# Rearranging the high/low split of the low-rank factors across partition groups, plus prologue load order

A Trainium2 kernel in raw Bass, reviewed for correctness before it was run.

## The reference

~~~python
import numpy as np
import jax
import jax.numpy as jnp
def _softmax(x, axis=-1):
    return jax.nn.softmax(x, axis=axis)
def _gelu(x):
    return jax.nn.gelu(x, approximate=True)
def _silu(x):
    return jax.nn.silu(x)
def _sigmoid(x):
    return jax.nn.sigmoid(x)
def _layernorm(x, axis=-1, eps=1e-05):
    m = jnp.mean(x, axis=axis, keepdims=True)
    v = jnp.var(x, axis=axis, keepdims=True)
    return (x - m) / jnp.sqrt(v + eps)
def _scatter_add(tgt, idx, src, axis=0):
    return tgt.at[idx].add(src)
def _segment_sum(src, seg, n):
    return jax.ops.segment_sum(src, seg, n)
kernel_name = 'mk_cond_resid_d2_seqx_r2_60581c'
def setup_inputs(seed: int=0):
    np.random.seed(seed)
    _w = jnp.asarray
    def _rec_inputs():
        import jax
        import jax.numpy as jnp
        _rk = jax.random.key(seed)
        x = -7.109e-05 + 0.9999 * jax.random.normal(jax.random.fold_in(_rk, 1), (8, 512, 2048), jnp.float32)
        _lenS = 512 - jax.random.randint(jax.random.fold_in(_rk, 7), (8,), 0, max(1, 512 // 4) + 1, jnp.int32)
        _lenS2 = 512 - jax.random.randint(jax.random.fold_in(_rk, 8), (8,), 0, max(1, 512 // 4) + 1, jnp.int32)
        itok_B_4_50 = jax.random.randint(jax.random.fold_in(_rk, 11), (8,), 4, 51, jnp.int32)
        itok_B_0_23 = jax.random.randint(jax.random.fold_in(_rk, 12), (8,), 0, 24, jnp.int32)
        return (x, itok_B_4_50, itok_B_0_23)
    x, itok_B_4_50, itok_B_0_23 = _rec_inputs()
    def _L0_cond_setup():
        import jax, jax.numpy as jnp
        import numpy as np
        RANK = 16
        ALPHA = 16.0
        SCALING = ALPHA / RANK
        key = jax.random.key(seed)
        k1, k2, k3, k4 = jax.random.split(key, 4)
        batch, n_tok, d_in, d_out, n_adapters, rank = (8, 1024, 2048, 2048, 64, RANK)
        x = jax.random.normal(k1, (batch, n_tok, d_in), dtype=jnp.float32)
        A = jax.random.normal(k2, (n_adapters, d_out, rank), dtype=jnp.float32) * 0.02
        B = jax.random.normal(k3, (n_adapters, rank, d_in), dtype=jnp.float32)
        adapter_ids = jax.random.randint(k4, (batch,), 0, n_adapters, dtype=jnp.int32)
        return {'x': x, 'A': A, 'B': B, 'adapter_ids': adapter_ids}
    _L0_cond_all = _L0_cond_setup()
    _L0_cond_in = {k: v for k, v in _L0_cond_all.items() if k in ('A', 'B')}
    del _L0_cond_all
    def _L1_cond_setup():
        import jax, jax.numpy as jnp
        import numpy as np
        R = 16
        ALPHA = 32
        SCALING = ALPHA / R
        SLOTS = 32
        IN_F = 2048
        OUT_F = 2048
        B, T = (8, 512)
        key = jax.random.key(seed)
        k1, k2, k3, k4, k5, k6 = jax.random.split(key, 6)
        x = jax.random.normal(k1, (B, T, IN_F), dtype=jnp.float32)
        adapter_mapping = jax.random.randint(k2, (B,), 0, SLOTS, dtype=jnp.int32)
        W = jax.random.normal(k3, (OUT_F, IN_F), dtype=jnp.float32) * 0.02
        b = jax.random.normal(k4, (OUT_F,), dtype=jnp.float32) * 0.02
        lora_As = jax.random.normal(k5, (SLOTS, IN_F, R), dtype=jnp.float32) * 0.02
        lora_Bs = jax.random.normal(k6, (SLOTS, R, OUT_F), dtype=jnp.float32) * 0.02
        return {'x': x, 'adapter_mapping': adapter_mapping, 'W': W, 'b': b, 'lora_As': lora_As, 'lora_Bs': lora_Bs}
    _L1_cond_all = _L1_cond_setup()
    _L1_cond_in = {k: v for k, v in _L1_cond_all.items() if k in ('W', 'b', 'lora_As', 'lora_Bs')}
    del _L1_cond_all
    return {'x': x, 'itok_B_4_50': itok_B_4_50, 'itok_B_0_23': itok_B_0_23, 'L0_cond_A': _L0_cond_in['A'], 'L0_cond_B': _L0_cond_in['B'], 'L1_cond_W': _L1_cond_in['W'], 'L1_cond_b': _L1_cond_in['b'], 'L1_cond_lora_As': _L1_cond_in['lora_As'], 'L1_cond_lora_Bs': _L1_cond_in['lora_Bs']}
def reference(x, itok_B_4_50, itok_B_0_23, L0_cond_A, L0_cond_B, L1_cond_W, L1_cond_b, L1_cond_lora_As, L1_cond_lora_Bs):
    import jax
    import jax.numpy as jnp
    def _L0_cond_ref(x, A, B, adapter_ids):
        import jax, jax.numpy as jnp
        import numpy as np
        RANK = 16
        ALPHA = 16.0
        SCALING = ALPHA / RANK
        B_req = B[adapter_ids]
        A_req = A[adapter_ids]
        Bx = jnp.einsum('bni,bri->bnr', x, B_req)
        out = jnp.einsum('bnr,bor->bno', Bx, A_req)
        return out * SCALING
    def _L1_cond_ref(x, adapter_mapping, W, b, lora_As, lora_Bs):
        import jax, jax.numpy as jnp
        import numpy as np
        R = 16
        ALPHA = 32
        SCALING = ALPHA / R
        SLOTS = 32
        IN_F = 2048
        OUT_F = 2048
        B, T = (8, 512)
        base_out = jnp.einsum('bti,oi->bto', x, W) + b
        A = lora_As[adapter_mapping]
        Bm = lora_Bs[adapter_mapping]
        lora_h = jnp.einsum('bti,bir->btr', x, A)
        lora_out = jnp.einsum('btr,bro->bto', lora_h, Bm)
        return base_out + lora_out * SCALING
    x = x + _L0_cond_ref(x, L0_cond_A, L0_cond_B, itok_B_4_50)
    x = x + _L1_cond_ref(x, itok_B_0_23, L1_cond_W, L1_cond_b, L1_cond_lora_As, L1_cond_lora_Bs)
    return x
_drawn_inputs = setup_inputs
def setup_inputs(seed=0):
    import zlib
    import numpy as np
    out = dict(_drawn_inputs(seed))
    spreads = {}
    factors = {'L1_cond_b': 8.0}
    for name, (base, spread) in spreads.items():
        noise = np.random.default_rng([zlib.crc32(name.encode()), seed]).standard_normal(out[name].shape)
        drawn = base * np.exp(spread * noise) if base else spread * noise
        out[name] = jnp.asarray(drawn.astype(out[name].dtype))
    for name, factor in factors.items():
        out[name] = (out[name] * factor).astype(out[name].dtype)
    return out
~~~

## The kernel before

This version passed the check below.

~~~python
from contextlib import ExitStack
import concourse.bass as bass
from concourse import mybir
F32 = mybir.dt.float32
F32R = mybir.dt.float32r
I32 = mybir.dt.int32
ALU = mybir.AluOpType
ACT = mybir.ActivationFunctionType
P = 128
NB = 8
T = 512
D = 2048
C = D // P
R = 16
REP = P // R
Q = 4
QC = C // Q
SCALE1 = 32.0 / R
XG = 2
XSLOTS = 4
DMA = 16
X_PAIRS = 2
Y_PAIR = 3
PAIRS = C // 2
def build(nc, x, ids0, ids1, a0, a0_down, b0, w, bias, a1, b1, eye, copies_of, out):
    with ExitStack() as ctx:
        def sb(name, shape, dt):
            return ctx.enter_context(nc.sbuf_tensor(name, shape, dt))
        def bank(name):
            return ctx.enter_context(nc.psum_tensor(name, [P, T], F32))
        def sem(name):
            return ctx.enter_context(nc.semaphore(name))
        act_hi = [sb(f"act_hi{i}", [P, C, T], F32R) for i in range(2)]
        act_lo = [sb(f"act_lo{i}", [P, C, T], F32R) for i in range(2)]
        x_stage = sb("x_stage", [P, XSLOTS, XG, T], F32)
        y_sum = sb("y_sum", [P, 2, T], F32)
        w_raw = [sb(f"w_raw{i}", [P, C + 1, P], F32) for i in range(2)]
        w_hi = sb("w_hi", [P, C + 1, P], F32R)
        w_lo = sb("w_lo", [P, C, P], F32R)
        b0_raw = sb("b0_raw", [P, C, R], F32)
        a1_raw = sb("a1_raw", [P, C, R], F32)
        a0_raw = sb("a0_raw", [P, C, R], F32)
        down = sb("down", [P, C, 4, 2, R], F32R)
        cross = sb("cross", [P, 4, 2, R], F32R)
        cross_small = sb("cross_small", [R, R], F32)
        copier = sb("copier", [R, P], F32)
        up0_raw = sb("up0_raw", [P, D], F32)
        up0 = sb("up0", [P, 2, 2, P], F32R)
        identity_raw = y_sum[:, 0, 0:P]
        identity = sb("identity", [P, P], F32R)
        rank0 = sb("rank0", [P, T], F32R)
        rank1 = [sb(f"rank1_{i}", [P, T], F32R) for i in range(2)]
        out_stage = [sb(f"out_stage{i}", [P, T], F32) for i in range(2)]
        bias_sb = sb("bias_sb", [P, C], F32)
        ids_sb = sb("ids_sb", [1, 2, NB], I32)
        acc = [bank(f"acc{i}") for i in range(2)]
        up_ps = [bank(f"up_ps{i}") for i in range(4)]
        down_ps = bank("down_ps")
        cross_ps = bank("cross_ps")
        ids_loaded = sem("ids_loaded")
        bias_loaded = sem("bias_loaded")
        identity_loaded = sem("identity_loaded")
        w_loaded = [sem(f"w_loaded{i}") for i in range(2)]
        x_loaded = [sem(f"x_loaded{i}") for i in range(XSLOTS)]
        x_rest_loaded = [sem(f"x_rest_loaded{i}") for i in range(XSLOTS)]
        b0_loaded = sem("b0_loaded")
        a1_loaded = sem("a1_loaded")
        a0_loaded = sem("a0_loaded")
        up0_loaded = sem("up0_loaded")
        w_hi_ready = sem("w_hi_ready")
        w_ready = sem("w_ready")
        quarter_done = sem("quarter_done")
        out_part = sem("out_part")
        out_ready = sem("out_ready")
        out_stored = [sem(f"out_stored{i}") for i in range(2)]
        x_hi_ready = sem("x_hi_ready")
        x_ready = sem("x_ready")
        down_hi_ready = sem("down_hi_ready")
        down_ready = sem("down_ready")
        down_done = sem("down_done")
        cross_done = sem("cross_done")
        cross_read = sem("cross_read")
        copies_done = sem("copies_done")
        copier_loaded = sem("copier_loaded")
        cross_hi_ready = sem("cross_hi_ready")
        cross_ready = sem("cross_ready")
        cross_zeroed = sem("cross_zeroed")
        rank1_done = sem("rank1_done")
        rank0_hi_ready = sem("rank0_hi_ready")
        rank0_ready = sem("rank0_ready")
        rank1_hi_ready = sem("rank1_hi_ready")
        rank1_ready = sem("rank1_ready")
        up0_hi_ready = sem("up0_hi_ready")
        up0_ready = sem("up0_ready")
        up0_done = sem("up0_done")
        y_part = sem("y_part")
        y_sum_ready = sem("y_sum_ready")
        y_hi_ready = sem("y_hi_ready")
        y_ready = sem("y_ready")
        block = ctx.enter_context(nc.Block())
        def first_x_stage(g):
            if g < XSLOTS:
                return x_stage[:, g], x_loaded[g]
            g -= XSLOTS
            half = w_raw[g // 2][:, 0:C, :].rearrange("p (g i k) f -> p g i (k f)", g=2, i=XG)
            return half[:, g % 2], x_rest_loaded[g]
        def f32(ap):
            return ap.bitcast(F32)
        def batches(eng, batch):
            with eng.Fori(0, NB // 2 - 1) as i:
                batch(2 * i, 0, True)
                batch(2 * i + 1, 1, True)
            batch(NB - 2, 0, True)
            batch(NB - 1, 1, False)
        @block.sync
        def _(sp):
            def load_w(n, o, s, k, first=False):
                if not first:
                    sp.wait_ge(w_ready, Q * (2 * k + s - 1))
                sp.dma_start(w_raw[s][:, 0:C, :],
                             w[bass.ds(o, 1)].rearrange("u p c f -> (u p) c f")).then_inc(w_loaded[s], DMA)
                a = sp.value_load(ids_sb[0:1, 1, bass.ds(n, 1)], min_val=0, max_val=b1.shape[0] - 1)
                sp.dma_start(
                    w_raw[s][:, C, :],
                    b1[bass.ds(a, 1), bass.ds(o, 1)].rearrange("u v r f -> (u v) r f")
                    .broadcast_to([REP, R, P])).then_inc(w_loaded[s], DMA)
            def load_x(m, g, first=False):
                if not first:
                    sp.wait_ge(x_ready, C * m + XG * (g - XSLOTS + 1))
                dst, loaded = first_x_stage(g) if first else (x_stage[:, g % XSLOTS], x_loaded[g % XSLOTS])
                sp.dma_start(dst, x[bass.ds(m, 1), :, XG * g:XG * (g + 1)]
                             .rearrange("u p c t -> (u p) c t")).then_inc(loaded, DMA)
            def store(n, j, s):
                t = C * n + 2 * j + s
                sp.wait_ge(out_ready, t + 1)
                sp.dma_start(out[bass.ds(t, 1)].rearrange("u p t -> (u p) t"),
                             out_stage[s][:, :]).then_inc(out_stored[s], DMA)
            def adapter(layer, m, table):
                a = sp.value_load(ids_sb[0:1, layer, bass.ds(m, 1)], min_val=0, max_val=table.shape[0] - 1)
                return table[bass.ds(a, 1)]
            def load_down(m, first=False):
                source = adapter(0, m, b0)
                if not first:
                    sp.wait_ge(down_ready, m)
                sp.dma_start(b0_raw[:, :, :], source.rearrange("u p c r -> (u p) c r")).then_inc(b0_loaded, DMA)
                source = adapter(1, m, a1)
                if not first:
                    sp.wait_ge(cross_done, m)
                sp.dma_start(a1_raw[:, :, :], source.rearrange("u p c r -> (u p) c r")).then_inc(a1_loaded, DMA)
                source = adapter(0, m, a0_down)
                sp.dma_start(a0_raw[:, :, :], source.rearrange("u p c r -> (u p) c r")).then_inc(a0_loaded, DMA)
            def load_up0(m, first=False):
                source = adapter(0, m, a0)
                if not first:
                    sp.wait_ge(up0_ready, PAIRS * m)
                sp.dma_start(up0_raw[:, :], source.broadcast_to([REP, R, D]))\
                  .then_inc(up0_loaded, DMA)
            sp.dma_start(ids_sb[:, 0, :], ids0).then_inc(ids_loaded, DMA)
            sp.dma_start(ids_sb[:, 1, :], ids1).then_inc(ids_loaded, DMA)
            for g in range(3):
                load_x(0, g, first=True)
            sp.wait_ge(ids_loaded, 2 * DMA)
            load_down(0, first=True)
            for g in range(3, C // XG):
                load_x(0, g, first=True)
            load_up0(0, first=True)
            sp.dma_start(identity_raw, eye).then_inc(identity_loaded, DMA)
            sp.dma_start(copier[:, :], copies_of).then_inc(copier_loaded, DMA)
            sp.wait_ge(x_ready, 3 * C // 4)
            load_w(0, 0, 0, 0, first=True)
            sp.wait_ge(x_ready, C)
            load_w(0, 1, 1, 0, first=True)
            sp.dma_start(bias_sb[:, :], bias).then_inc(bias_loaded, DMA)
            for g in range(2):
                load_x(1, g)
            load_down(1)
            load_up0(1)
            def batch(n, par, ahead):
                m = n + 1
                def pair(j, x_groups=((), ()), fresh=False):
                    for s in range(2):
                        if not fresh:
                            load_w(n, 2 * (j + 1) + s, s, PAIRS * n + j + 1)
                        elif ahead:
                            load_w(m, s, s, PAIRS * m)
                        for g in x_groups[s]:
                            load_x(m, g)
                        store(n, j, s)
                if ahead:
                    pair(0, ((2, 3), (4, 5)))
                    pair(1, ((6, 7), ()))
                    with sp.Fori(2, PAIRS - 1) as j:
                        pair(j)
                else:
                    with sp.Fori(0, PAIRS - 1) as j:
                        pair(j)
                more = not isinstance(n, int)
                if more:
                    load_down(n + 2)
                    load_up0(n + 2)
                pair(PAIRS - 1, fresh=True)
                if more:
                    for g in range(2):
                        load_x(n + 2, g)
            for s in range(2):
                sp.sem_inc(out_stored[s], DMA)
            batches(sp, batch)
            for s in range(2):
                sp.wait_ge(out_stored[s], DMA * (NB * PAIRS + 1))
        @block.tensor
        def _(pe):
            def multiply_quarter(s, q, par):
                for c in range(QC * q, QC * (q + 1)):
                    pe.matmul(acc[s][:, :], w_hi[:, c, :], act_hi[par][:, c, :], start=(c == 0), stop=False)
                    pe.matmul(acc[s][:, :], w_hi[:, c, :], act_lo[par][:, c, :], start=False, stop=False)
                    mm = pe.matmul(acc[s][:, :], w_lo[:, c, :], act_hi[par][:, c, :],
                                   start=False, stop=(c == C - 1))
                mm.then_inc(quarter_done, 1)
            def step(n, o, s, par, between={}):
                t = C * n + o
                pe.wait_ge(out_part, t + 1)
                for q in range(Q):
                    pe.wait_ge(w_ready, Q * t + q + 1)
                    if q == Q - 1:
                        pe.wait_ge(rank1_ready, n + 1)
                        pe.matmul(acc[s][:, :], w_hi[:, C, :], rank1[par][:, :], start=False, stop=False)
                    multiply_quarter(s, q, par)
                    if q in between:
                        between[q]()
            def down_project(m, par):
                pe.wait_ge(down_ready, m + 1)
                for c in range(C):
                    if c % QC == 0:
                        pe.wait_ge(x_ready, C * m + c + QC)
                    weights = down[:, c, :, :, :].rearrange("p g h r -> p (g h r)")
                    pe.matmul(down_ps[:, :], weights, act_hi[par][:, c, :], start=(c == 0), stop=False)
                    mm = pe.matmul(down_ps[:, :], weights, act_lo[par][:, c, :], start=False, stop=(c == C - 1))
                mm.then_inc(down_done, 1)
                pe.wait_ge(a0_loaded, DMA * (m + 1))
                pe.wait_ge(a1_loaded, DMA * (m + 1))
                for c in range(C):
                    mm = pe.matmul(cross_ps[0:R, 0:R], a0_raw[:, c, :], a1_raw[:, c, :],
                                   start=(c == 0), stop=(c == C - 1))
                mm.then_inc(cross_done, 1)
            def copy_cross(m):
                pe.wait_ge(cross_read, m + 1)
                pe.matmul(cross_ps[:, 0:R], copier[:, :], cross_small[:, :], start=True, stop=True)\
                  .then_inc(copies_done, 1)
            def add_cross(m):
                pe.wait_ge(rank0_ready, m + 1)
                pe.wait_ge(cross_ready, m + 1)
                pe.matmul(down_ps[:, :], cross[:, :, :, :].rearrange("p g h r -> p (g h r)"), rank0[:, :],
                          start=False, stop=True, skip_group_check=True).then_inc(rank1_done, 1)
            def up_project(m, i, s):
                k = 2 * i + s
                pe.wait_ge(rank0_ready, m + 1)
                pe.wait_ge(up0_ready, PAIRS * m + k + 1)
                pe.wait_ge(y_part, C * m + 2 * (k - 1))
                for u in range(2):
                    pe.matmul(up_ps[2 * s + u][:, :], up0[:, s, u, :], rank0[:, :], start=True, stop=True)\
                      .then_inc(up0_done, 1)
            def first_up_project(k):
                pe.wait_ge(rank0_ready, 1)
                pe.wait_ge(up0_ready, k + 1)
                if k >= 2:
                    pe.wait_ge(y_ready, 2 * (k - 1))
                for u in range(2):
                    ps = up_ps[2 * (k % 2) + u]
                    pe.matmul(ps[:, :], up0[:, k % 2, u, :], rank0[:, :], start=True, stop=False)
                    pe.matmul(ps[:, :], identity[:, :], act_lo[0][:, 2 * k + u, :], start=False, stop=False)
                    pe.matmul(ps[:, :], identity[:, :], act_hi[0][:, 2 * k + u, :], start=False, stop=True)\
                      .then_inc(up0_done, 1)
            down_project(0, 0)
            first_up_project(0)
            pe.wait_ge(copier_loaded, DMA)
            copy_cross(0)
            first_up_project(1)
            add_cross(0)
            for q in range(Q):
                if q < Q - 1:
                    first_up_project(2 * q + 2)
                    first_up_project(2 * q + 3)
                pe.wait_ge(w_ready, q + 1)
                pe.wait_ge(y_ready, QC * (q + 1))
                if q == Q - 1:
                    pe.wait_ge(rank1_ready, 1)
                    pe.matmul(acc[0][:, :], w_hi[:, C, :], rank1[0][:, :], start=False, stop=False)
                multiply_quarter(0, q, 0)
            def batch(n, par, ahead, started=False):
                m = n + 1
                def pair(j, window=None):
                    for s in range(2):
                        up = {} if window is None else {1: lambda: up_project(m, window, s)}
                        step(n, 2 * j + s, s, par, up)
                if not ahead:
                    with pe.Fori(0, PAIRS) as j:
                        pair(j)
                    return
                if started:
                    step(n, 1, 1, par)
                    pair(1)
                else:
                    with pe.Fori(0, X_PAIRS) as j:
                        pair(j)
                step(n, 4, 0, par)
                down_project(m, 1 - par)
                step(n, 5, 1, par, {0: lambda: copy_cross(m), 1: lambda: add_cross(m)})
                with pe.Fori(0, PAIRS // 2) as i:
                    pair(Y_PAIR + i, window=i)
                pair(PAIRS - 1)
            batch(0, 0, True, started=True)
            batch(1, 1, True)
            with pe.Fori(1, NB // 2 - 1) as i:
                batch(2 * i, 0, True)
                batch(2 * i + 1, 1, True)
            batch(NB - 2, 0, True)
            batch(NB - 1, 1, False)
        @block.scalar
        def _(act):
            def split_w(q, s, k):
                if q == 0:
                    act.wait_ge(w_loaded[s], 2 * DMA * (k + 1))
                end = QC * (q + 1) + (q == Q - 1)
                act.activation(w_hi[:, QC * q:end, :], w_raw[s][:, QC * q:end, :], ACT.Copy)\
                   .then_inc(w_hi_ready, 1)
            def step(n, j, s, auxiliary=(), last=False):
                o = 2 * j + s
                t = C * n + o
                for q in range(Q):
                    if q < len(auxiliary) and auxiliary[q]:
                        auxiliary[q]()
                    if not last:
                        act.wait_ge(quarter_done, Q * t + q + 1)
                        split_w(q, 1 - s, PAIRS * n + j + s)
            def split_down(m, first=False):
                act.wait_ge(b0_loaded, DMA * (m + 1))
                act.wait_ge(a1_loaded, DMA * (m + 1))
                if not first:
                    act.wait_ge(down_done, m)
                for g in range(4):
                    ins = act.activation(down[:, :, g, 0, :], (b0_raw, a1_raw)[g // 2][:, :, :], ACT.Copy)
                ins.then_inc(down_hi_ready, 1)
            def split_x(c, source, loaded, k, par):
                act.wait_ge(loaded, DMA * (k + 1))
                act.activation(act_hi[par][:, bass.ds(c, 1), :].rearrange("p u t -> p (u t)"),
                               source, ACT.Copy).then_inc(x_hi_ready, 1)
            def split_rank0(m):
                act.wait_ge(down_done, m + 1)
                act.activation(rank0[0:P // 2, :], down_ps[0:P // 2, :], ACT.Copy).then_inc(rank0_hi_ready, 1)
            def read_cross(m):
                act.wait_ge(cross_done, m + 1)
                act.activation(cross_small[:, :], cross_ps[0:R, 0:R], ACT.Copy).then_inc(cross_read, 1)
            def split_cross(m, first=False):
                if first:
                    act.wait_ge(cross_zeroed, 1)
                act.wait_ge(copies_done, m + 1)
                act.activation(cross[:, 2:4, 0, :], cross_ps[:, 0:R].unsqueeze(1).broadcast_to([P, 2, R]),
                               ACT.Copy).then_inc(cross_hi_ready, 1)
            def split_rank1(m, par):
                act.wait_ge(rank1_done, m + 1)
                act.activation(rank1[par][P // 2:P, :], down_ps[P // 2:P, :], ACT.Copy, scale=SCALE1)\
                   .then_inc(rank1_hi_ready, 1)
            def split_up0(m, i, s, first=False):
                k = 2 * i + s
                act.wait_ge(up0_loaded, DMA * (m + 1))
                if not first:
                    act.wait_ge(up0_done, C * m + 2 * (k - 1))
                act.activation(up0[:, s, :, :].rearrange("p c f -> p (c f)"),
                               up0_raw[:, bass.ds(2 * P * k, 2 * P)], ACT.Copy).then_inc(up0_hi_ready, 1)
            def split_y(m, i, s, par):
                for u in range(2):
                    c = 4 * i + 2 * s + u
                    act.wait_ge(y_sum_ready, C * (m - 1) + c + 1)
                    act.activation(act_hi[par][:, bass.ds(c, 1), :].rearrange("p u t -> p (u t)"),
                                   y_sum[:, u, :], ACT.Copy).then_inc(y_hi_ready, 1)
            def first_split_y(k):
                for c in range(2 * k, 2 * k + 2):
                    act.wait_ge(up0_done, c + 1)
                    act.activation(act_hi[0][:, c, :], up_ps[c % 4][:, :], ACT.Copy).then_inc(y_hi_ready, 1)
            def first_split_x(cs):
                for c in cs:
                    source, loaded = first_x_stage(c // XG)
                    split_x(c, source[:, c % XG, :], loaded, 0, 0)
            first_split_x(range(QC))
            split_down(0, first=True)
            first_split_x(range(QC, C))
            split_rank0(0)
            read_cross(0)
            act.wait_ge(identity_loaded, DMA)
            act.activation(identity[:, :], identity_raw, ACT.Copy)
            split_up0(0, 0, 0, first=True)
            split_up0(0, 0, 1, first=True)
            split_cross(0, first=True)
            split_w(0, 0, 0)
            for k in range(PAIRS):
                first_split_y(k)
                if k + 2 < PAIRS:
                    split_up0(0, (k + 2) // 2, k % 2)
                if k == 1:
                    split_rank1(0, 0)
                if k % 2 and k // 2 + 1 < Q:
                    split_w(k // 2 + 1, 0, 0)
            def batch(n, par, ahead):
                m, new = n + 1, 1 - par
                loads = C // XG // XSLOTS
                def pair(j, aux=None, last=False):
                    work = aux or (lambda s: ())
                    step(n, j, 0, work(0))
                    step(n, j, 1, work(1), last)
                def x_work(j):
                    def of_step(s):
                        return [(lambda i=i: split_x(8 * j + 4 * s + i,
                                                     x_stage[:, 2 * s + i // XG, i % XG, :],
                                                     x_loaded[2 * s + i // XG], loads * m + j - 1, new))
                                for i in range(4)]
                    return of_step
                def y_work(i):
                    def of_step(s):
                        return [lambda: split_up0(m, i, s), None, None, lambda: split_y(m, i, s, new)]
                    return of_step
                if not ahead:
                    with act.Fori(0, PAIRS - 1) as j:
                        pair(j)
                    pair(PAIRS - 1, last=True)
                    return
                split_down(m)
                with act.Fori(0, X_PAIRS) as j:
                    pair(j, x_work(j))
                step(n, 2, 0)
                split_rank0(m)
                read_cross(m)
                step(n, 2, 1, (None, lambda: split_cross(m), None, lambda: split_rank1(m, new)))
                with act.Fori(0, PAIRS // 2) as i:
                    pair(Y_PAIR + i, y_work(i))
                pair(PAIRS - 1)
            batches(act, batch)
        @block.vector
        def _(dve):
            def split_w(t, q, s):
                dve.wait_ge(w_hi_ready, Q * t + q + 1)
                if q == Q - 1:
                    for g in (1, 3):
                        rows = slice(32 * g, 32 * (g + 1))
                        dve.tensor_tensor(w_hi[rows, C, :], w_raw[s][rows, C, :], f32(w_hi[rows, C, :]),
                                          ALU.subtract)
                cs = slice(QC * q, QC * (q + 1))
                dve.tensor_tensor(w_lo[:, cs, :], w_raw[s][:, cs, :], f32(w_hi[:, cs, :]), ALU.subtract)\
                   .then_inc(w_ready, 1)
            def half(tile, par, c):
                return tile[par][:, bass.ds(c, 1), :].rearrange("p u t -> p (u t)")
            def finish(n, j, s, par):
                o = 2 * j + s
                t = C * n + o
                dve.wait_ge(quarter_done, Q * (t + 1))
                dve.wait_ge(out_stored[s], DMA * (PAIRS * n + j + 1))
                dve.scalar_tensor_tensor(out=out_stage[s][:, :], in0=acc[s][:, :],
                                         scalar=bias_sb[:, bass.ds(o, 1)], in1=f32(half(act_hi, par, o)),
                                         op0=ALU.add, op1=ALU.add).then_inc(out_part, 1)
                dve.wait_ge(out_part, t + 3)
                dve.tensor_tensor(out_stage[s][:, :], out_stage[s][:, :], f32(half(act_lo, par, o)), ALU.add)\
                   .then_inc(out_ready, 1)
            def step(n, j, s, par, auxiliary=(), last=False):
                t = C * n + 2 * j + s
                for q in range(Q):
                    if q < len(auxiliary) and auxiliary[q]:
                        auxiliary[q]()
                    if not last:
                        split_w(t + 1, q, 1 - s)
                finish(n, j, s, par)
            def split_down(m):
                dve.wait_ge(down_hi_ready, m + 1)
                for g in range(4):
                    ins = dve.tensor_tensor(down[:, :, g, 1, :], (b0_raw, a1_raw)[g // 2][:, :, :],
                                            f32(down[:, :, g, 0, :]), ALU.subtract)
                ins.then_inc(down_ready, 1)
            def split_x(m, c, source, par):
                dve.wait_ge(x_hi_ready, C * m + c + 1)
                dve.tensor_tensor(half(act_lo, par, c), source, f32(half(act_hi, par, c)), ALU.subtract)\
                   .then_inc(x_ready, 1)
            def split_rank0(m):
                dve.wait_ge(rank0_hi_ready, m + 1)
                dve.tensor_tensor(rank0[P // 2:P, :], down_ps[0:P // 2, :], f32(rank0[0:P // 2, :]),
                                  ALU.subtract).then_inc(rank0_ready, 1)
            def split_cross(m):
                dve.wait_ge(cross_hi_ready, m + 1)
                for g in (1, 3):
                    rows = slice(32 * g, 32 * (g + 1))
                    ins = dve.tensor_tensor(cross[rows, 2:4, 0, :],
                                            cross_ps[rows, 0:R].unsqueeze(1).broadcast_to([32, 2, R]),
                                            f32(cross[rows, 2:4, 0, :]), ALU.subtract)
                ins.then_inc(cross_ready, 1)
            def split_rank1(m, par):
                dve.wait_ge(rank1_hi_ready, m + 1)
                dve.scalar_tensor_tensor(out=rank1[par][0:P // 2, :], in0=down_ps[P // 2:P, :], scalar=SCALE1,
                                         in1=f32(rank1[par][P // 2:P, :]), op0=ALU.mult, op1=ALU.subtract)\
                   .then_inc(rank1_ready, 1)
            def split_up0(m, i, s):
                k = 2 * i + s
                dve.wait_ge(up0_hi_ready, PAIRS * m + k + 1)
                for g in (1, 3):
                    rows = slice(32 * g, 32 * (g + 1))
                    win = up0[rows, s, :, :].rearrange("p c f -> p (c f)")
                    ins = dve.tensor_tensor(win, up0_raw[rows, bass.ds(2 * P * k, 2 * P)], f32(win),
                                            ALU.subtract)
                ins.then_inc(up0_ready, 1)
            def sum_y(m, i, s, par):
                for u in range(2):
                    c = 4 * i + 2 * s + u
                    dve.wait_ge(up0_done, C * m + c + 1)
                    dve.tensor_tensor(y_sum[:, u, :], up_ps[2 * s + u][:, :], f32(half(act_hi, par, c)),
                                      ALU.add).then_inc(y_part, 1)
                for u in range(2):
                    c = 4 * i + 2 * s + u
                    dve.wait_ge(y_part, C * m + c + 1)
                    dve.tensor_tensor(y_sum[:, u, :], y_sum[:, u, :], f32(half(act_lo, par, c)),
                                      ALU.add).then_inc(y_sum_ready, 1)
            def split_y(m, i, s, par):
                for u in range(2):
                    c = 4 * i + 2 * s + u
                    dve.wait_ge(y_hi_ready, C * m + c + 1)
                    dve.tensor_tensor(half(act_lo, par, c), y_sum[:, u, :], f32(half(act_hi, par, c)),
                                      ALU.subtract).then_inc(y_ready, 1)
            def first_split_y(k):
                for c in range(2 * k, 2 * k + 2):
                    dve.wait_ge(y_hi_ready, c + 1)
                    dve.tensor_tensor(act_lo[0][:, c, :], up_ps[c % 4][:, :], f32(act_hi[0][:, c, :]),
                                      ALU.subtract).then_inc(y_ready, 1)
            def first_split_x(cs):
                for c in cs:
                    split_x(0, c, first_x_stage(c // XG)[0][:, c % XG, :], 0)
            dve.sem_inc(out_part, 2)
            dve.sem_inc(y_part, C)
            dve.memset(f32(cross[:, :, :, :]), 0.0).then_inc(cross_zeroed, 1)
            first_split_x(range(QC))
            split_down(0)
            first_split_x(range(QC, C))
            split_rank0(0)
            split_up0(0, 0, 0)
            split_up0(0, 0, 1)
            split_cross(0)
            split_w(0, 0, 0)
            for k in range(PAIRS):
                first_split_y(k)
                if k + 2 < PAIRS:
                    split_up0(0, (k + 2) // 2, k % 2)
                if k == 1:
                    split_rank1(0, 0)
                if k % 2 and k // 2 + 1 < Q:
                    split_w(0, k // 2 + 1, 0)
            dve.wait_ge(bias_loaded, DMA)
            def batch(n, par, ahead):
                m, new = n + 1, 1 - par
                def pair(j, aux=None, last=False):
                    work = aux or (lambda s: ())
                    step(n, j, 0, par, work(0))
                    step(n, j, 1, par, work(1), last)
                def x_work(j):
                    return lambda s: [(lambda i=i: split_x(m, 8 * j + 4 * s + i,
                                                           x_stage[:, 2 * s + i // XG, i % XG, :], new))
                                      for i in range(4)]
                def y_work(i):
                    def of_step(s):
                        return [lambda: split_up0(m, i, s), None, lambda: sum_y(m, i, s, new),
                                lambda: split_y(m, i, s, new)]
                    return of_step
                if not ahead:
                    with dve.Fori(0, PAIRS - 1) as j:
                        pair(j)
                    pair(PAIRS - 1, last=True)
                    return
                split_down(m)
                with dve.Fori(0, X_PAIRS) as j:
                    pair(j, x_work(j))
                step(n, 2, 0, par)
                split_rank0(m)
                step(n, 2, 1, par, (None, lambda: split_cross(m), None, lambda: split_rank1(m, new)))
                with dve.Fori(0, PAIRS // 2) as i:
                    pair(Y_PAIR + i, y_work(i))
                pair(PAIRS - 1)
            batches(dve, batch)
def kernel(x, itok_B_4_50, itok_B_0_23, L0_cond_A, L0_cond_B, L1_cond_W, L1_cond_b,
           L1_cond_lora_As, L1_cond_lora_Bs):
    import numpy as np
    import concourse.bacc as bacc
    from concourse.bass_utils import run_bass_kernel_spmd
    def laid(a, shape, order):
        return np.ascontiguousarray(np.asarray(a).reshape(shape).transpose(order))
    n0, n1 = L0_cond_A.shape[0], L1_cond_lora_As.shape[0]
    arrays = {
        "x": laid(x, (NB, T, C, P), (0, 3, 2, 1)),
        "ids0": laid(itok_B_4_50, (1, NB), (0, 1)),
        "ids1": laid(itok_B_0_23, (1, NB), (0, 1)),
        "a0": laid(L0_cond_A, (n0, D, R), (0, 2, 1)),
        "a0_down": laid(L0_cond_A, (n0, C, P, R), (0, 2, 1, 3)),
        "b0": laid(L0_cond_B, (n0, R, C, P), (0, 3, 2, 1)),
        "w": laid(L1_cond_W, (C, P, C, P), (0, 3, 2, 1)),
        "bias": laid(L1_cond_b, (C, P), (1, 0)),
        "a1": laid(L1_cond_lora_As, (n1, C, P, R), (0, 2, 1, 3)),
        "b1": laid(L1_cond_lora_Bs, (n1, R, C, P), (0, 2, 1, 3)),
        "eye": np.eye(P, dtype=np.float32),
        "copies_of": np.tile(np.eye(R, dtype=np.float32), (1, REP)),
    }
    nc = bacc.Bacc("TRN2", target_bir_lowering=False, num_devices=1, dynamic_dma_scratch_size=1024)
    aps = [nc.dram_tensor(name, a.shape, mybir.dt.from_np(a.dtype), kind="ExternalInput").ap()
           for name, a in arrays.items()]
    out = nc.dram_tensor("out", (NB * C, P, T), F32, kind="ExternalOutput").ap()
    build(nc, *aps, out)
    got = run_bass_kernel_spmd(nc, [arrays], core_ids=[0]).results[0]["out"]
    return np.ascontiguousarray(got.reshape(NB, C, P, T).transpose(0, 3, 1, 2)).reshape(NB, T, D)
~~~

## The change

Each low-rank product keeps its four high/low cross terms stacked on the four 32-partition groups of one contraction. The change swaps the patterns: the projected activations `rank0` and `rank1` become high, low, high, low, and the weights `up0`, `cross` and the `C` column of `w_hi` become high, high, low, low. Each weight's low half is then one 64-partition VectorE subtraction instead of two 32-partition ones, in the operations that repeat most often. The prologue also issues the first adapter loads after two x groups instead of three, and `WINDOWS` names the up-projection count.

~~~diff
--- before.py
+++ after.py
@@ -21,8 +21,11 @@
 DMA = 16
 X_PAIRS = 2
 Y_PAIR = 3
 PAIRS = C // 2
+WINDOWS = C // 2
+GROUPS = [slice(32 * g, 32 * (g + 1)) for g in range(4)]
+HALVES = [slice(0, P // 2), slice(P // 2, P)]
 def build(nc, x, ids0, ids1, a0, a0_down, b0, w, bias, a1, b1, eye, copies_of, out):
     with ExitStack() as ctx:
         def sb(name, shape, dt):
             return ctx.enter_context(nc.sbuf_tensor(name, shape, dt))
@@ -151,18 +154,18 @@
                 sp.dma_start(a0_raw[:, :, :], source.rearrange("u p c r -> (u p) c r")).then_inc(a0_loaded, DMA)
             def load_up0(m, first=False):
                 source = adapter(0, m, a0)
                 if not first:
-                    sp.wait_ge(up0_ready, PAIRS * m)
+                    sp.wait_ge(up0_ready, WINDOWS * m)
                 sp.dma_start(up0_raw[:, :], source.broadcast_to([REP, R, D]))\
                   .then_inc(up0_loaded, DMA)
             sp.dma_start(ids_sb[:, 0, :], ids0).then_inc(ids_loaded, DMA)
             sp.dma_start(ids_sb[:, 1, :], ids1).then_inc(ids_loaded, DMA)
-            for g in range(3):
+            for g in range(2):
                 load_x(0, g, first=True)
             sp.wait_ge(ids_loaded, 2 * DMA)
             load_down(0, first=True)
-            for g in range(3, C // XG):
+            for g in range(2, C // XG):
                 load_x(0, g, first=True)
             load_up0(0, first=True)
             sp.dma_start(identity_raw, eye).then_inc(identity_loaded, DMA)
             sp.dma_start(copier[:, :], copies_of).then_inc(copier_loaded, DMA)
@@ -253,9 +256,9 @@
                           start=False, stop=True, skip_group_check=True).then_inc(rank1_done, 1)
             def up_project(m, i, s):
                 k = 2 * i + s
                 pe.wait_ge(rank0_ready, m + 1)
-                pe.wait_ge(up0_ready, PAIRS * m + k + 1)
+                pe.wait_ge(up0_ready, WINDOWS * m + k + 1)
                 pe.wait_ge(y_part, C * m + 2 * (k - 1))
                 for u in range(2):
                     pe.matmul(up_ps[2 * s + u][:, :], up0[:, s, u, :], rank0[:, :], start=True, stop=True)\
                       .then_inc(up0_done, 1)
@@ -345,9 +348,11 @@
                 act.activation(act_hi[par][:, bass.ds(c, 1), :].rearrange("p u t -> p (u t)"),
                                source, ACT.Copy).then_inc(x_hi_ready, 1)
             def split_rank0(m):
                 act.wait_ge(down_done, m + 1)
-                act.activation(rank0[0:P // 2, :], down_ps[0:P // 2, :], ACT.Copy).then_inc(rank0_hi_ready, 1)
+                for rows in HALVES:
+                    ins = act.activation(rank0[rows, :], down_ps[HALVES[0], :], ACT.Copy)
+                ins.then_inc(rank0_hi_ready, 1)
             def read_cross(m):
                 act.wait_ge(cross_done, m + 1)
                 act.activation(cross_small[:, :], cross_ps[0:R, 0:R], ACT.Copy).then_inc(cross_read, 1)
             def split_cross(m, first=False):
@@ -357,10 +362,11 @@
                 act.activation(cross[:, 2:4, 0, :], cross_ps[:, 0:R].unsqueeze(1).broadcast_to([P, 2, R]),
                                ACT.Copy).then_inc(cross_hi_ready, 1)
             def split_rank1(m, par):
                 act.wait_ge(rank1_done, m + 1)
-                act.activation(rank1[par][P // 2:P, :], down_ps[P // 2:P, :], ACT.Copy, scale=SCALE1)\
-                   .then_inc(rank1_hi_ready, 1)
+                for rows in HALVES:
+                    ins = act.activation(rank1[par][rows, :], down_ps[HALVES[1], :], ACT.Copy, scale=SCALE1)
+                ins.then_inc(rank1_hi_ready, 1)
             def split_up0(m, i, s, first=False):
                 k = 2 * i + s
                 act.wait_ge(up0_loaded, DMA * (m + 1))
                 if not first:
@@ -391,11 +397,11 @@
             split_up0(0, 0, 0, first=True)
             split_up0(0, 0, 1, first=True)
             split_cross(0, first=True)
             split_w(0, 0, 0)
-            for k in range(PAIRS):
+            for k in range(WINDOWS):
                 first_split_y(k)
-                if k + 2 < PAIRS:
+                if k + 2 < WINDOWS:
                     split_up0(0, (k + 2) // 2, k % 2)
                 if k == 1:
                     split_rank1(0, 0)
                 if k % 2 and k // 2 + 1 < Q:
@@ -438,12 +444,10 @@
         def _(dve):
             def split_w(t, q, s):
                 dve.wait_ge(w_hi_ready, Q * t + q + 1)
                 if q == Q - 1:
-                    for g in (1, 3):
-                        rows = slice(32 * g, 32 * (g + 1))
-                        dve.tensor_tensor(w_hi[rows, C, :], w_raw[s][rows, C, :], f32(w_hi[rows, C, :]),
-                                          ALU.subtract)
+                    lo = w_hi[HALVES[1], C, :]
+                    dve.tensor_tensor(lo, w_raw[s][HALVES[1], C, :], f32(lo), ALU.subtract)
                 cs = slice(QC * q, QC * (q + 1))
                 dve.tensor_tensor(w_lo[:, cs, :], w_raw[s][:, cs, :], f32(w_hi[:, cs, :]), ALU.subtract)\
                    .then_inc(w_ready, 1)
             def half(tile, par, c):
@@ -478,32 +482,30 @@
                 dve.tensor_tensor(half(act_lo, par, c), source, f32(half(act_hi, par, c)), ALU.subtract)\
                    .then_inc(x_ready, 1)
             def split_rank0(m):
                 dve.wait_ge(rank0_hi_ready, m + 1)
-                dve.tensor_tensor(rank0[P // 2:P, :], down_ps[0:P // 2, :], f32(rank0[0:P // 2, :]),
-                                  ALU.subtract).then_inc(rank0_ready, 1)
+                for g in (1, 3):
+                    ins = dve.tensor_tensor(rank0[GROUPS[g], :], down_ps[GROUPS[1], :],
+                                            f32(rank0[GROUPS[g], :]), ALU.subtract)
+                ins.then_inc(rank0_ready, 1)
             def split_cross(m):
                 dve.wait_ge(cross_hi_ready, m + 1)
-                for g in (1, 3):
-                    rows = slice(32 * g, 32 * (g + 1))
-                    ins = dve.tensor_tensor(cross[rows, 2:4, 0, :],
-                                            cross_ps[rows, 0:R].unsqueeze(1).broadcast_to([32, 2, R]),
-                                            f32(cross[rows, 2:4, 0, :]), ALU.subtract)
-                ins.then_inc(cross_ready, 1)
+                lo = cross[HALVES[1], 2:4, 0, :]
+                dve.tensor_tensor(lo, cross_ps[HALVES[1], 0:R].unsqueeze(1).broadcast_to([P // 2, 2, R]),
+                                  f32(lo), ALU.subtract).then_inc(cross_ready, 1)
             def split_rank1(m, par):
                 dve.wait_ge(rank1_hi_ready, m + 1)
-                dve.scalar_tensor_tensor(out=rank1[par][0:P // 2, :], in0=down_ps[P // 2:P, :], scalar=SCALE1,
-                                         in1=f32(rank1[par][P // 2:P, :]), op0=ALU.mult, op1=ALU.subtract)\
-                   .then_inc(rank1_ready, 1)
+                for g in (1, 3):
+                    lo = rank1[par][GROUPS[g], :]
+                    ins = dve.scalar_tensor_tensor(out=lo, in0=down_ps[GROUPS[3], :], scalar=SCALE1,
+                                                   in1=f32(lo), op0=ALU.mult, op1=ALU.subtract)
+                ins.then_inc(rank1_ready, 1)
             def split_up0(m, i, s):
                 k = 2 * i + s
-                dve.wait_ge(up0_hi_ready, PAIRS * m + k + 1)
-                for g in (1, 3):
-                    rows = slice(32 * g, 32 * (g + 1))
-                    win = up0[rows, s, :, :].rearrange("p c f -> p (c f)")
-                    ins = dve.tensor_tensor(win, up0_raw[rows, bass.ds(2 * P * k, 2 * P)], f32(win),
-                                            ALU.subtract)
-                ins.then_inc(up0_ready, 1)
+                dve.wait_ge(up0_hi_ready, WINDOWS * m + k + 1)
+                lo = up0[HALVES[1], s, :, :].rearrange("p c f -> p (c f)")
+                dve.tensor_tensor(lo, up0_raw[HALVES[1], bass.ds(2 * P * k, 2 * P)], f32(lo), ALU.subtract)\
+                   .then_inc(up0_ready, 1)
             def sum_y(m, i, s, par):
                 for u in range(2):
                     c = 4 * i + 2 * s + u
                     dve.wait_ge(up0_done, C * m + c + 1)
@@ -538,11 +540,11 @@
             split_up0(0, 0, 0)
             split_up0(0, 0, 1)
             split_cross(0)
             split_w(0, 0, 0)
-            for k in range(PAIRS):
+            for k in range(WINDOWS):
                 first_split_y(k)
-                if k + 2 < PAIRS:
+                if k + 2 < WINDOWS:
                     split_up0(0, (k + 2) // 2, k % 2)
                 if k == 1:
                     split_rank1(0, 0)
                 if k % 2 and k // 2 + 1 < Q:
~~~

## The check

The check is the build for the chip, then a run in the instruction-level simulator with its race detector on. The run must end, and the outputs must be finite and agree with the reference within bounds. The ways it can end:

A. it passes
B. a data race: two accesses to the same memory (SBUF, PSUM or DRAM) that nothing orders, a PSUM bank conflict among them
C. a semaphore race: a wait that different increments can meet, or an increment or clear that is not ordered with a wait and can change what the wait sees
D. deadlock or hang: instructions wait on each other for ever, whether the build finds the cycle, the simulator stops, or the run times out
E. NaN or inf turns up in an output or on the way
F. wrong values: finite, but they differ from the reference by more than the check allows
G. a read of memory that was never written or still holds another tile's data, or an access out of bounds
H. the build refuses the kernel: no space, an operand or instruction that the hardware rules do not allow, or a check of the builder such as low-precision accumulation
I. the chip stops the program with an error

## The review, before the run

**Algebra of the four groups.** `down` flattens `(g h r)`, so row p of `down_ps` is 32g+16h+r. Rows 0–31 and 32–63 both hold the b0 projection, and rows 64–95 and 96–127 both hold the a1 projection.
- ScalarE now writes the rounded `down_ps[HALVES[0], :]` to both halves of `rank0`. VectorE then replaces groups 1 and 3 with `down_ps[GROUPS[1], :]` minus what is there.
- Group 3 of `rank0` (rows 96–127) came from source rows 32–63, which is `GROUPS[1]`, so the residual matches. Group 1 matches too.
- For `rank1` the source is rows 64–127. Groups 1 and 3 both came from rows 96–127, which is `GROUPS[3]`. The scale of 2 is applied on both engines.
- Activations are H,L,H,L and weights are H,H,L,L, giving HH, LH, HL and LL once each. All three consumers were converted: `up0` and `cross` against `rank0`, and `w_hi[:, C, :]` against `rank1`. A missed one would give wrong values; none is missed.
- Group 0 (high) and group 1 (low) come from duplicate PSUM rows with identical stationary columns. `add_cross` adds the same columns to g=2 and g=3, so the duplicates stay equal.
- Row index modulo 16 is still r everywhere, through the `REP` broadcasts and `copies_of`.

**`rank0` reuse.** ScalarE now also writes rows 64–127. It waits `down_done, m + 1`, raised by PE after every `up_project` and `add_cross` of the previous batch. VectorE's earlier writes reach that point through `rank0_ready`. This is ordered.

**`rank1` reuse.** ScalarE now writes all rows after `rank1_done, m + 1`. `add_cross(m)` follows all of batch m-2 in PE order, and batch m-2 was the last reader of that parity. This is ordered.

**`down_ps`.** ScalarE reads twice and increments on the second read, and VectorE waits for that. The earlier `split_down` already relied on one increment after several instructions on each engine. `add_cross` waits `rank0_ready`. The next `down_project` follows PE's `rank1_ready, n + 1` wait. There is no bank overlap.

**In-place subtractions.** The group 1 and group 3 instructions write disjoint rows, and neither reads the other's result. The 64-row forms read and write the same view, as the 32-row forms did.

**Counts.** `rank0_hi_ready`, `rank0_ready`, `rank1_hi_ready`, `rank1_ready`, `cross_ready` and `up0_ready` still rise once per call. `WINDOWS` is 16//2 = 8, equal to `PAIRS`, so the waits `WINDOWS * m` and `WINDOWS * m + k + 1` are unchanged. Windows k = 2i+s run 0..7 over four trips.

**`w_hi` column C.** ScalarE writes it in quarter 3, since `end` is 17. VectorE patches rows 64–127 before `w_ready`. PE reads it after that wait, and the next overwrite waits `quarter_done`.

**Prologue order.** `first_split_x(range(QC))` needs only g = 0 and 1, now the two groups before the adapter loads. Every x group keeps its own slot and semaphore, and `ids_loaded` still guards `value_load`. The new order creates no cycle.

**Operand rules.** Starts and sizes are 0/64, 64/64, 32/32 and 96/32. The 64-row `w` and `up0` subtractions have both SBUF inputs at partition 64.

The least trusted place is the pair of mixed-start instructions. One reads `down_ps[GROUPS[1], :]` at 32 with `rank0[GROUPS[3], :]` at 96. The other reads `down_ps[GROUPS[3], :]` at 96 with `rank1` at 32. The Trainium skill's VectorE page limits both the compiler's refusal and the hang to two SBUF inputs; here one input is PSUM. ScalarE also now shifts partitions between source and destination. VectorE did that in the passing version, and each operand has its own start address.

**Uninitialised reads and numerics.** All rows of `rank0` and `rank1` are written before use. `cross` is still zeroed first and `cross_zeroed` is awaited. The precision terms are the same as before.

Chances: A 93%, B 1.5%, C 0.5%, D 0.5%, E 0.3%, F 1.2%, G 0.5%, H 2.2%, I 0.3%.

Forecast: A

## The result

The version passed the check.

## Which parts matter

Each of these was run through the same check:

- the change without its part at lines 155 to 160 (from `sp.wait_ge(up0_ready, PAIRS * m)`) of the kernel before: failed with a data race ("RaceCondition: Single-core race (core 0) / WRITE(x_stage) without proper synchronization with prior op WRITE(x_stage) that updates x_loaded2 to 16, but this WRITE only waited on x_loaded2 >= 0. Both are SDMA packets (numbered per (queue, engine) ring, over the whole run, in the order their producers registered them): prior is packets on HWDGE queue of SP (qSPDynamicHW) engines 0,1,2,3,4,5,6,7,8,9,10,11,12,13,14,15 (#4 on engine 0); current is packets on HWDGE queue of SP (qSPDynamicHW) engines 0,1,2,3,4,5,6,7,8,9,10,11,12,13,14,15 (#8 on engine 0): same ")
- the change without its part at lines 349 to 362 (from `act.activation(rank0[0:P // 2, :], down_ps[0:P // 2, :], ACT.Copy).the`) of the kernel before: read memory that it had not written, or went out of bounds ("RuntimeError: Attempt to read data for sbuf tensor rank0 (id: 26) accessed memory that's uninitialized")
- the change without its part at lines 482 to 544 (from `dve.tensor_tensor(rank0[P // 2:P, :], down_ps[0:P // 2, :], f32(rank0[`) of the kernel before: gave wrong values ("output 0 (8, 512, 2048): relative error 1.049e-01 (under 2e-2 is asked for); farthest at (1, 272, 1535): 8.211416244506836 for 12.84260368347168")

## Why

**The four cross terms, layer 1.** The change moves the activations to high, low, high, low and the weights to high, high, low, low. With `rank1` against `w_hi[:, C, :]`, the groups give HH, LH, HL, LL, once each. The run without the part at lines 482 to 544 shows what a half-finished swap costs.
- In that run ScalarE still writes the rounded, scaled rows 64–127 of `down_ps` to both halves of `rank1`. VectorE's old subtraction fills only `out=rank1[par][0:P // 2, :]`, so `rank1` becomes L, L, H, H.
- The new `split_w` keeps the `C` column at H, H, L, L. The products are then LH, LH, HL, HL, so the leading HH term is gone. The tool reported "relative error 1.049e-01 (under 2e-2 is asked for)".
- By the same count, the layer-0 side of that run stays consistent. `rank0` is H, H, L, L, and the old `up0` and `cross` are H, L, H, L. The error therefore points at the `rank1` pairing. This attribution is worked out from the code; `split_rank1` alone was not run.

**Rows that VectorE now reads back.** The new `split_rank0` subtracts `f32(rank0[GROUPS[g], :])` for g = 1 and 3, so rows 96–127 of `rank0` must already hold the rounded value. ScalarE's loop `for rows in HALVES:` supplies them, and `ins.then_inc(rank0_hi_ready, 1)` sits on the second activation. Without the part at lines 349 to 362, ScalarE fills only rows 0–63. The g = 1 instruction then finds written rows and the g = 3 instruction does not. The tool named it: "Attempt to read data for sbuf tensor rank0 (id: 26) accessed memory that's uninitialized". The old `split_rank1` would have left group 1 of `rank1` unwritten in the same way, but the run stopped at `rank0`.

**Source rows of each residual.** The residual in rows 96–127 of `rank0` uses `down_ps[GROUPS[1], :]`, since ScalarE copied those rows from 32–63. For `rank1` the source is `GROUPS[3]`. The passing run supports both choices. It does not single them out: by the code, groups 0 and 1 of `down_ps` hold equal values, and so do groups 2 and 3.

**Prologue loads.** Two loop bounds moved together: `for g in range(2)` and `for g in range(2, C // XG)`. The run without lines 155 to 160 puts the first bound back to 3 and keeps the second at 2, so x group 2 is loaded twice into slot 2. The detector reported a write of `x_stage` that "only waited on x_loaded2 >= 0". Its packet numbers fit if each DMA puts one packet number on engine 0. Two id loads and groups 0 and 1 take #0 to #3, group 2 is #4, three adapter loads take #5 to #7, and the second group 2 is #8. This does not show that the old order races: with both bounds at 3, the kernel before passed.

**Reuse.** `split_rank0` overwrites all of `rank0` after `act.wait_ge(down_done, m + 1)`, which PE raises after its earlier reads in program order. `split_rank1` waits `rank1_done`, which PE raises after the last batch that read that parity. The race detector accepted both.

**What the evidence leaves open.** `WINDOWS` equals `PAIRS` at 8, so those edits change no count. The 64-row subtraction in `split_w` was not left out alone, and neither were the `split_cross` and `split_up0` merges. No timing is shown, so no speed gain is established.

## On a chip

The instructions that pair `down_ps` at partition 32 with `rank0` at 96, and `down_ps` at 96 with `rank1` at 32, have not been run on a chip. By the Trainium skill's page "VectorE: DVE Perf Modes", the hang and the compiler's refusal both concern SBUF inputs that start apart, and here one input of each is in PSUM, so neither is expected. The page calls its rule for held instructions, which its hang rule uses, a model, and no chip run is shown.

## The review in hindsight

The forecast was right. What decided it was deriving the group contents row by row: "Activations are H,L,H,L and weights are H,H,L,L, giving HH, LH, HL and LL once each", together with the check that every consumer was converted and "A missed one would give wrong values; none is missed." The run without the VectorE part gave wrong values, by the count above from a mismatch of that kind; there it was the `rank1` split, not a consumer, that was left unconverted. "All rows of `rank0` and `rank1` are written before use" is the condition that the run without the ScalarE part breaks.

There is one small gap. For the prologue the review says "Every x group keeps its own slot and semaphore". It never states that the two ranges meet, so that each group is issued exactly once. That is the property the first reduced run violates. In the version under review `range(2)` and `range(2, C // XG)` do meet, so the conclusion stands.

The place named as least trusted, the mixed start partitions, built and simulated without complaint.

## What to carry to other kernels

When high and low halves are stacked along a contraction, write out the group pattern of both operands after every edit and multiply them group by group; swapping one side without the other can drop the leading term while everything stays finite. When a subtraction is made in place, check that the earlier writer now fills every row it reads back. When a load loop is split in two, check that the end of the first range equals the start of the second, because an overlap, as in the first reduced run, can reload a slot with nothing ordering the two writes.
